# A change to a kernel

A Trainium2 kernel in raw Bass. Each change is traced through the code before it is run; then its result is given, and at the end why.

## The inputs

The reference program's inputs, by name, type and shape:

~~~text
x: float32 [2, 1024, 256]
ctx_1024: float32 [2, 77, 256]
L0_attn_g1: float32 [256]
L0_attn_Wq: float32 [1024, 256]
L0_attn_Wkv: float32 [128, 256]
L0_attn_Wout: float32 [256, 1024]
L0_attn_g2: float32 [256]
L0_xattn_W_q: float32 [256, 256]
L0_xattn_b_q: float32 [256]
L0_xattn_W_k: float32 [256, 256]
L0_xattn_b_k: float32 [256]
L0_xattn_W_v: float32 [256, 256]
L0_xattn_b_v: float32 [256]
L0_xattn_W_out: float32 [256, 256]
L0_xattn_b_out: float32 [256]
L0_ffn_w_router: float32 [256, 4]
L0_ffn_w_v: float32 [4, 256, 2048]
L0_ffn_w_proj: float32 [4, 1024, 256]
~~~

## The kernel

This version passes the check below. Parts that the changes do not touch are left out, as marked.

~~~python
from contextlib import ExitStack
import concourse.bass as bass
from concourse import mybir
F32 = mybir.dt.float32
F32R = mybir.dt.float32r
I32 = mybir.dt.int32
ACT = mybir.ActivationFunctionType
ALU = mybir.AluOpType
AX = mybir.AxisListType
P = 128
BATCH, SEQ, DIM = 2, 1024, 256
TOKENS = BATCH * SEQ
TILES = TOKENS // P
TPB = SEQ // P
CH = DIM // P
HEADS, DH = 16, 64
GROUPS = 4
HPG = HEADS // GROUPS
QKV = HEADS * DH + 2 * DH
NQ = 3
QB = QKV // NQ
HPB = QB // DH
CTX, CPAD = 77, 80
XH, XD = 16, 16
HK = XH * CPAD
HKC = HK // P
SB = 4 * CPAD
EXP, HID = 4, 1024
SORTED = TOKENS // P + EXP - 1
ROW = DIM + 1
EPS = 1e-5
SIM_SCALE = 16.0
NEG = -1e30
RING = 4
KV = TPB + 2
XS = 4
WB = 3
STAGES = [
    ("xattn_out", 0, -3, 0.00), ("heads_out", 3, -1, 0.02), ("z2_turn", 0, -2, 0.04),
    ("q_turn", 0, 1, 0.06), ("q_turn", 1, 1, 0.09), ("out_turn", 0, -1, 0.12), ("out_turn", 1, -1, 0.14),
    ("x2_logits", 0, -3, 0.15), ("q_turn", 2, 1, 0.17), ("norm_x", 0, 2, 0.19),
    ("q_turn", 3, 1, 0.21), ("q_turn", 4, 1, 0.23),
    ("heads_out", 0, 0, 0.26), ("out_proj", 0, -1, 0.27), ("z_turn", 0, 2, 0.30),
    ("scores", 0, -2, 0.33), ("scores", 1, -2, 0.37), ("xa_norm", 0, -1, 0.39),
    ("scores", 2, -2, 0.41), ("scores", 3, -2, 0.45),
    ("qkv", 0, 2, 0.48), ("x1_stats", 0, -1, 0.50), ("heads_out", 1, 0, 0.51), ("qkv", 1, 2, 0.53),
    ("probs_exp", 0, -2, 0.55), ("qkv", 2, 2, 0.57), ("z2_norm", 0, -1, 0.59), ("qkv_squares", 0, 2, 0.61),
    ("probs_sum", 0, -2, 0.63), ("qkv_sums", 0, 2, 0.66), ("probs_norm", 0, -2, 0.69),
    ("heads_out", 2, 0, 0.76), ("q_norm", 0, 2, 0.80), ("probs_turn", 0, -2, 0.83),
    ("q_high", 0, 2, 0.86), ("probs_turn", 1, -2, 0.88), ("q_low", 0, 2, 0.92), ("probs_turn", 2, -2, 0.94),
]
READER = {
    "z_turn": ["act"], "qkv": ["act"] * 3, "q_turn": ["act", "dve", "act", "dve", "act"],
    "heads_out": ["dve"] * 4, "out_turn": ["act"] * 2, "out_proj": ["dve"], "z2_turn": ["act"],
    "scores": ["dve"] * 4, "probs_turn": ["act", "dve", "act"], "xattn_out": ["dve"],
}
LN = 4
AHEAD = 3
LATER = {"pe": 0, "dve": 2, "act": 3, "pool": 3}
IDLE_POSITIONS = 8
MIN_POSITIONS = 4
FIRST_SLOT, LAST_SLOT = -2, TILES - 1 + 3
def plan_steps():
    steps, start = [], []
    for t in range(TILES):
        for g in range(GROUPS):
            start.append(len(steps))
            steps += [(t, g, j) for j in range(t % TPB + 1)]
    start.append(len(steps))
    return steps, start
def plan_side(start, freed):
    positions, side = [], []
    counts = {e: sum(1 for q, _ in freed if q == e) for e in ("act", "dve")}
    for slot in range(FIRST_SLOT, LAST_SLOT + 1):
        if 0 <= slot < TILES:
            own = range(start[GROUPS * slot], start[GROUPS * (slot + 1)])
            ks = []
            for n, k in enumerate(own):
                ks += [k] + [None] * (max(len(own), MIN_POSITIONS) * (n + 1) // len(own) - len(ks) - 1)
        else:
            ks = [None] * IDLE_POSITIONS
        here = [[] for _ in ks]
        for name, part, shift, at in sorted(STAGES, key=lambda s: s[3]):
            t = slot + shift
            if not 0 <= t < TILES:
                continue
            job = None
            if name in READER:
                e = READER[name][part]
                counts[e] += 1
                job = len(freed)
                freed.append((e, counts[e]))
            here[int(at * len(ks))].append((name, part, t, job))
        positions += ks
        side += here
    return positions, side
def build(nc, x, wqkv_t, wout_t, g1, g2, ctx_t, xwq, xwk_t, xwv_t, xwout_t, biases, xbout,
          wr_t, w_v, w_proj, out):
    steps, group_start = plan_steps()
    N_STEPS = len(steps)
    setup = [("kv", m) for m in range(4)]
    for b in range(BATCH):
        setup += [("g", b, c, n) for c in range(CH) for n in range(4)]
        setup += [("bias", b, n) for n in range(4)]
        setup += [("v", b, n) for n in range(HKC)]
    freed = []
    for s in setup:
        e = "dve" if s[0] == "kv" else "act"
        freed.append((e, 1 + sum(1 for q, _ in freed if q == e)))
    positions, side = plan_side(group_start, freed)
    group_end = {group_start[n + 1] - 1: n for n in range(len(group_start) - 1)}
    job_of = {(name, part, t): job for here in side for name, part, t, job in here}
    N_SIDE = len(freed)
    x_rows = x.rearrange("(t p) d -> p t d", p=P)
    with ExitStack() as keep:
        def sem(name):
            return keep.enter_context(nc.semaphore(name))
        def sb(ctx, name, shape, dt=F32):
            return ctx.enter_context(nc.sbuf_tensor(name, shape, dt))
        under = ExitStack()
        fz = sb(under, "fz", [P, DIM])
        fzh = sb(under, "fzh", [P, CH, P], F32R)
        fzl = sb(under, "fzl", [P, CH, P], F32R)
        gate = sb(under, "gate", [P, 2, HID])
        hT = sb(under, "hT", [P, HID // P, P])
        under.close()
        xall = sb(keep, "xall", [P, TILES, ROW])
        ident = sb(keep, "ident", [P, P])
        half = sb(keep, "half", [P, HEADS + 2])
        logits = sb(keep, "logits", [P, TILES, EXP])
        pos_i = sb(keep, "pos_i", [P, TILES], I32)
        expert_i = sb(keep, "expert_i", [P, SORTED + 1], I32)
        tri = sb(keep, "tri", [P, P])
        ones = sb(keep, "ones", [P, P])
        pad_row = sb(keep, "pad_row", [P, ROW])
        idnum = sb(keep, "idnum", [P, TILES], I32)
        early = ExitStack()
        wqkv = sb(early, "wqkv", [P, CH, QKV])
# ... lines 139 to 143 left out
        G = [sb(early, f"G{b}", [P, CH, HK]) for b in range(BATCH)]
        BI = [sb(early, f"BI{b}", [P, HK], F32R) for b in range(BATCH)]
        VP = [sb(early, f"VP{b}", [P, HKC, DIM]) for b in range(BATCH)]
# ... lines 147 to 161 left out
        kvT = sb(temp, "kvT", [P, 4, BATCH, CPAD])
        own = sb(temp, "own", [P, 8, CPAD])
        kbd = sb(temp, "kbd", [P, CH, 8, CPAD])
        vbd = sb(temp, "vbd", [P, CH, 8, CPAD])
# ... lines 166 to 234 left out
        S = [keep.enter_context(nc.psum_tensor(f"S{n}", [P, 512], F32)) for n in range(AHEAD)]
        O = [keep.enter_context(nc.psum_tensor(f"O{n}", [P, 512], F32)) for n in range(2)]
        W = [keep.enter_context(nc.psum_tensor(f"W{n}", [P, 512], F32)) for n in range(WB)]
        HT = [W[2], S[2]]
        sorted_rows = nc.dram_tensor("sorted_rows", [SORTED * P, ROW], F32, kind="Internal").ap()
# ... lines 240 to 249 left out
        act_freed = sem("act_freed")
        dve_freed = sem("dve_freed")
        own_ok = sem("own_ok")
        bd_ready = sem("bd_ready")
# ... lines 254 to 324 left out
        def freed_wait(eng, job):
            if job >= WB:
                who, n = freed[job - WB]
                eng.wait_ge(act_freed if who == "act" else dve_freed, n)
        def store(pool, n):
            pool.wait_ge(res_ready, n + 1)
            pool.indirect_dma_start(out=out, out_offset=bass.IndirectOffsetOnAxis(
                ap=xs[:, n % XS, DIM:ROW].bitcast(I32), axis=0), in_=res[:, n % 2, :], in_offset=None,
                bounds_check=TOKENS - 1, oob_is_err=False).then_inc(stored[n % 2], 16)
        def program(engine):
            for n in range(len(positions) + LATER[engine]):
                k = positions[n] if n < len(positions) else None
                m = n - LATER[engine]
                yield k, side[m] if m >= 0 else []
        def freed_count(name, part, t):
            return freed[job_of[name, part, t]][1]
        def job_count(name, part, t):
            return job_of[name, part, t] + 1
# ... lines 343 to 373 left out
        def _(pool):
            nc.gpsimd.memset(ident[:], 0.0).then_inc(consts, 1)
            nc.gpsimd.memset(tri[:], 1.0).then_inc(consts, 1)
            nc.gpsimd.memset(own[:], 1.0).then_inc(consts, 1)
            nc.gpsimd.memset(rowm[:], 0.0).then_inc(consts, 1)
            nc.gpsimd.memset(half[:], -0.5).then_inc(consts, 1)
# ... lines 380 to 385 left out
            nc.gpsimd.affine_select(out=tri[:], in_=tri[:], compare_op=ALU.is_gt, fill=0.0, base=0,
                                    pattern=[[1, P]], channel_multiplier=-1).then_inc(consts, 1)
            nc.gpsimd.affine_select(out=own[:], in_=own[:], compare_op=ALU.is_ge, fill=0.0, base=0,
                                    pattern=[[-XD, 8], [0, CPAD]], channel_multiplier=1).then_inc(own_ok, 1)
            for n in range(2):
                nc.gpsimd.affine_select(out=rowm[:, n:n + 1], in_=rowm[:, n:n + 1], compare_op=ALU.not_equal,
                                        fill=1.0, base=-n, pattern=[[0, 1]], channel_multiplier=1).then_inc(consts, 1)
            pool.wait_ge(own_ok, 1)
            nc.gpsimd.affine_select(out=own[:], in_=own[:], compare_op=ALU.is_ge, fill=0.0, base=XD - 1,
                                    pattern=[[XD, 8], [0, CPAD]], channel_multiplier=-1).then_inc(own_ok, 1)
            nc.gpsimd.iota(xall[:, :, DIM:ROW].bitcast(I32), pattern=[[P, TILES], [0, 1]], base=0,
# ... lines 397 to 411 left out
            def root():
                nonlocal n_root
                n_root += 1
                pool.wait_ge(ln_step, n_root)
                if n_root > LN:
                    pool.wait_ge(ln_step, n_root)
                nc.gpsimd.tensor_tensor(rs2[:, n_root % LN, :], ri2[:, n_root % LN, :], half[:, 0:1], ALU.pow).then_inc(ln_root, 1)
            for k, stages in program("pool"):
                if k is not None and steps[k][2] == steps[k][0] % TPB:
                    pool.wait_ge(p_ready, k + 1)
                    blk = pr[:, k % RING, :].rearrange("p (h q) -> p h q", h=HPG)
                    nc.gpsimd.affine_select(out=blk, in_=blk, compare_op=ALU.is_ge, fill=0.0, base=0,
                                            pattern=[[0, HPG], [1, P]], channel_multiplier=-1).then_inc(masked, 1)
                for name, part, t, job in stages:
                    if name == "qkv_sums":
                        pool.wait_ge(ssc_ready, t + 1)
                        if t >= 1:
                            pool.wait_ge(qn_ready, t)
                        nc.gpsimd.tensor_tensor(rn[:, 0:HEADS + 1], ssc[:, 0:HEADS + 1], half[:, 0:HEADS + 1],
                                                ALU.pow).then_inc(rn_ready, 1)
                    elif name == "q_low":
                        pool.wait_ge(qhi_ready, t + 1)
                        pool.wait_ge(qlo_ready, t + 1)
                        if t >= KV:
                            pool.wait_ge(pv_done, group_start[GROUPS * TPB * ((t - KV) // TPB + 1)])
                        vs = t % KV
                        nc.gpsimd.tensor_copy(vhi[:, vs, 0:DH], qhl[:, HEADS + 1, 0, :].bitcast(F32)).then_inc(v_ready, 1)
                        nc.gpsimd.tensor_copy(vlo[:, vs, 0:DH], qhl[:, HEADS + 1, 1, :].bitcast(F32)).then_inc(v_ready, 1)
                    elif name == "out_proj":
                        root()
                    elif name == "xa_norm":
                        pool.wait_ge(xa_ready, t + 1)
                        nc.gpsimd.tensor_tensor(xa[:], xa[:], g2b[:], ALU.mult).then_inc(xa_step, 1)
                        pool.wait_ge(xa_step, t + 1)
                        nc.gpsimd.tensor_tensor(xall[:, t, 0:DIM], xall[:, t, 0:DIM], xa[:], ALU.add)\
                            .then_inc(x1_ready, 1)
                    elif name == "x1_stats":
                        root()
                    elif name == "z2_norm":
                        pool.wait_ge(z2_ready, t + 1)
                        nc.gpsimd.tensor_tensor(xall[:, t, 0:DIM], xall[:, t, 0:DIM], boutb[:], ALU.add)\
                            .then_inc(x1b_ready, 1)
                    elif name == "probs_norm":
                        pool.wait_ge(rsm_ready, t + 1)
                        nc.gpsimd.tensor_tensor(sc[:], sc[:], rsm[:].unsqueeze(2).broadcast_to([P, XH, CPAD]),
                                                ALU.mult).then_inc(pn_ready, 1)
                    elif name == "xattn_out":
                        root()
            pool.wait_ge(pad_out, 16 * SORTED)
# ... lines 461 to 464 left out
            for t in range(TILES):
                pool.indirect_dma_start(out=sorted_rows, out_offset=bass.IndirectOffsetOnAxis(ap=pos_i[:, t:t + 1], axis=0),
                                        in_=xall[:, t, :], in_offset=None).then_inc(scattered, 16)
            for n in range(SORTED):
                pool.wait_ge(f_step, n + 1)
# ... lines 470 to 477 left out
        def _(act):
            def carry_off(G_):
                act.wait_ge(pv_done, group_start[G_ + 1])
                if G_ >= 2:
                    act.wait_ge(rl_ready, G_ - 1)
                nc.scalar.copy(oT[0:DH + 1, G_ % 2, :], O[G_ % 2][0:DH + 1, :]).then_inc(ot_ready, 1)
            act.dma_start(wqkv[:], wqkv_t.rearrange("(c p) n -> p c n", p=P)).then_inc(w_in, 16)
            act.dma_start(g1c[:], g1).then_inc(w_in, 16)
            for job, s in enumerate(setup):
                if s[0] == "kv":
                    continue
# ... lines 489 to 493 left out
                elif s[0] == "bias":
                    _, b, n = s
                    if b > 0 and n == 0:
                        act.wait_ge(bias_step, 5 * b)
                    nc.scalar.copy(braw[:, n * SB:(n + 1) * SB], w[:, 0:SB]).then_inc(act_freed, 1)
                else:
                    _, b, n = s
                    nc.scalar.copy(VP[b][:, n, :], w[:, 0:DIM]).then_inc(act_freed, 1)
            for n, (k, stages) in enumerate(program("act")):
                if k is not None:
                    act.wait_ge(s_ready, k + 1)
                    if k >= RING:
                        act.wait_ge(pl_ready, k - RING + 1)
                    nc.scalar.activation(pr[:, k % RING, :], S[k % AHEAD][:], ACT.Exp, scale=SIM_SCALE)\
                        .then_inc(p_ready, 1)
                if 0 <= n - AHEAD < len(positions) and positions[n - AHEAD] in group_end:
                    carry_off(group_end[positions[n - AHEAD]])
                for name, part, t, job in stages:
                    if name == "z_turn":
                        act.wait_ge(side_ready, job + 1)
                        if t >= 1:
                            act.wait_ge(side_ready, job_count("qkv", 2, t - 1))
                        nc.scalar.copy(zT[:].rearrange("p c n -> p (c n)"), W[job % WB][:, 0:DIM]).then_inc(act_freed, 1)
                    elif name == "qkv":
                        act.wait_ge(side_ready, job + 1)
                        if t >= 1 and part == 0:
                            act.wait_ge(qn_ready, t)
                            act.wait_ge(sq_ready, t)
                        nc.scalar.copy(qraw[:, part * QB:(part + 1) * QB], W[job % WB][:, 0:QB]).then_inc(act_freed, 1)
                    elif name == "qkv_squares":
                        act.wait_ge(act_freed, freed_count("qkv", 2, t))
                        if t >= 1:
                            act.wait_ge(ss_ready, t)
                        nc.scalar.activation(sq[:], qraw[:], ACT.Square).then_inc(sq_ready, 1)
                    elif name == "q_high":
                        act.wait_ge(qn_ready, t + 1)
                        if t >= 1:
                            act.wait_ge(side_ready, job_count("q_turn", 4, t - 1))
                            act.wait_ge(v_ready, 2 * t)
                            act.wait_ge(kdup_ready, 2 * t)
                        nc.scalar.copy(qhl[:, :, 0, :], qn[:]).then_inc(qhi_ready, 1)
                    elif name == "q_turn" and part in (0, 2):
                        act.wait_ge(side_ready, job + 1)
                        if t >= 2:
                            act.wait_ge(s_ready, group_start[GROUPS * (t - 1)])
                        nc.scalar.copy(qT[t % 2][:, 4 * part:4 * part + 4, :].rearrange("p h q -> p (h q)"),
                                       W[job % WB][:]).then_inc(act_freed, 1)
                    elif name == "q_turn" and part == 4:
                        act.wait_ge(side_ready, job + 1)
                        if t >= KV:
                            act.wait_ge(s_ready, group_start[GROUPS * TPB * ((t - KV) // TPB + 1)])
                        nc.scalar.copy(kT[:, t % KV].rearrange("p a k -> p (a k)"), W[job % WB][:, 0:2 * P])\
                            .then_inc(act_freed, 1)
                    elif name == "out_turn":
                        act.wait_ge(side_ready, job + 1)
                        if t >= 1 and part == 0:
                            act.wait_ge(side_ready, job_count("out_proj", 0, t - 1))
                        nc.scalar.copy(onT[:, 4 * part:4 * part + 4, :].rearrange("p c q -> p (c q)"), W[job % WB][:])\
                            .then_inc(act_freed, 1)
                    elif name == "z2_turn":
                        act.wait_ge(side_ready, job + 1)
                        if t >= 1:
                            act.wait_ge(side_ready, job_count("scores", 3, t - 1))
                        nc.scalar.copy(z2T[:].rearrange("p c n -> p (c n)"), W[job % WB][:, 0:DIM]).then_inc(act_freed, 1)
                    elif name == "probs_exp":
                        act.wait_ge(sc_ready, t + 1)
                        nc.scalar.activation(sc[:], sc[:], ACT.Exp).then_inc(pe_ready, 1)
                    elif name == "probs_turn" and part != 1:
                        act.wait_ge(side_ready, job + 1)
                        if t >= 1 and part == 0:
                            act.wait_ge(side_ready, job_count("xattn_out", 0, t - 1))
                        c = min(4, HKC - 4 * part)
                        nc.scalar.copy(pT[:, 4 * part:4 * part + c, :].rearrange("p c q -> p (c q)"),
                                       W[job % WB][:, 0:c * P]).then_inc(act_freed, 1)
            act.wait_ge(act_freed, max(n for e, n in freed if e == "act"))
            act.wait_ge(pe_ready, TILES)
            act.wait_ge(qhi_ready, TILES)
# ... lines 571 to 574 left out
            def rows_high(n):
                act.wait_ge(f_turn, n + 1)
                if n >= 1:
                    act.wait_ge(up_ready, 2 * n)
                nc.scalar.copy(fzh[:].rearrange("p c n -> p (c n)"), W[0][:, 0:DIM]).then_inc(fzh_ready, 1)
            def hidden_out(n):
                for c in range(2):
                    act.wait_ge(h_turned, 2 * n + c + 1)
                    if n >= 1 and c == 0:
                        act.wait_ge(down_ready, n)
                    nc.scalar.copy(hT[:, 4 * c:4 * c + 4, :].rearrange("p c q -> p (c q)"), HT[c][:]).then_inc(hT_ready, 1)
# ... lines 586 to 598 left out
        def _(dve):
# ... lines 600 to 602 left out
            def own_step(ins):
                nonlocal n_self
                n_self += 1
                ins.then_inc(ln_self, 1)
                dve.wait_ge(ln_self, n_self)
            def root_of(src):
                nonlocal n_ln
                n_ln += 1
                n = n_ln % LN
                own_step(nc.vector.bn_stats(st2[:], src))
                own_step(nc.vector.bn_aggr(mv2[:, n, :], st2[:]))
                if n_ln > LN:
                    dve.wait_ge(ln_root, n_ln - LN)
                nc.vector.tensor_scalar(ri2[:, n, :], mv2[:, n, 1:2], EPS, None, ALU.add).then_inc(ln_step, 1)
            def normed(out_, src):
                nonlocal n_used
                n_used += 1
                dve.wait_ge(ln_root, n_used)
                return nc.vector.tensor_scalar(out_, src, mv2[:, n_used % LN, 0:1], rs2[:, n_used % LN, :],
                                               ALU.subtract, ALU.mult)
# ... lines 623 to 637 left out
            for c in range(CH):
                nc.vector.tensor_scalar(wqkv[:, c, :], wqkv[:, c, :], g1c[:, c:c + 1], None, ALU.mult).then_inc(wq_scaled, 1)
            dve.wait_ge(wk_in, 16 * 6)
            for m in range(CH):
                nc.vector.tensor_copy(bqb[:, m, :], bcol[:, 0, m:m + 1].broadcast_to([P, P])).then_inc(bd_ready, 1)
            for m in range(4):
                dve.wait_ge(side_ready, m + 1)
                src = W[m % WB][:, 0:BATCH * CTX].rearrange("p (b k) -> p b k", b=BATCH)
                nc.vector.tensor_scalar(kvT[:, m, :, 0:CTX], src, bcol[:, 1 + m // CH, m % CH:m % CH + 1],
                                        0.25 if m < CH else 1.0, ALU.add, ALU.mult).then_inc(dve_freed, 1)
            dve.wait_ge(dve_freed, 4)
            dve.wait_ge(own_ok, 2)
            dve.wait_ge(consts, 14)
            for b in range(BATCH):
                if b > 0:
                    dve.wait_ge(side_ready, 4 + 22 * b)
                for m in range(CH):
                    for dst, src in ((kbd, m), (vbd, CH + m)):
                        nc.vector.tensor_tensor(dst[:, m], own[:], kvT[:, src, b, :].unsqueeze(1).broadcast_to([P, 8, CPAD]),
                                                ALU.mult).then_inc(bd_ready, 1)
                dve.wait_ge(act_freed, 22 * b + 12)
# ... lines 659 to 664 left out
                dve.wait_ge(bias_step, 5 * b + 3)
                nc.vector.tensor_scalar(blo[:], blo[:], rowm[:, 1:2], None, ALU.mult).then_inc(bias_step, 1)
                dve.wait_ge(bias_step, 5 * b + 4)
                nc.vector.scalar_tensor_tensor(out=BI[b][:], in0=bhi[:].bitcast(F32), scalar=rowm[:, 0:1], in1=blo[:],
                                               op0=ALU.mult, op1=ALU.add).then_inc(bias_step, 1)
            nc.vector.tensor_scalar(pick[:], ones[:], rowm[:, 0:1], rowm[:, 1:2], ALU.mult, ALU.add).then_inc(bias_step, 1)
            dve.wait_ge(bias_step, 5 * BATCH + 1)
            dve.wait_ge(side_ready, len(setup))
            dve.wait_ge(act_freed, len(setup) - 4)
            nc.vector.memset(vhi[:, :, DH:DH + 2].bitcast(F32), 1.0).then_inc(dconst, 1)
            nc.vector.memset(vlo[:, :, DH:DH + 2].bitcast(F32), 0.0).then_inc(dconst, 1)
            dve.wait_ge(rstd_ok, 1)
            diag = 0
            for k, stages in program("dve"):
                if k is not None:
                    t, _, j = steps[k]
                    if j == t % TPB:
                        diag += 1
                        dve.wait_ge(masked, diag)
                    else:
                        dve.wait_ge(p_ready, k + 1)
                    if k >= RING:
# ... lines 687 to 690 left out
                                            ALU.subtract).then_inc(pl_ready, 1)
                for name, part, t, job in stages:
                    if name == "norm_x":
                        if t >= 2:
                            dve.wait_ge(side_ready, job_count("z_turn", 0, t - 2))
                        nc.vector.tensor_scalar(z[t % 2][:], xall[:, t, 0:DIM], mv[:, t, 0:1], rstd[:, t:t + 1],
                                                ALU.subtract, ALU.mult).then_inc(z_ready, 1)
                    elif name == "qkv_sums":
                        dve.wait_ge(sq_ready, t + 1)
                        if t >= 1:
                            dve.wait_ge(ssc_ready, t)
                        nc.vector.tensor_reduce(ss[:], sq[:].rearrange("p (h d) -> p h d", d=DH), AX.X, ALU.add)\
                            .then_inc(ss_ready, 1)
                        dve.wait_ge(ss_ready, t + 1)
                        if t >= 1:
                            dve.wait_ge(rn_ready, t)
                        nc.vector.tensor_tensor(ssc[:], ss[:], floor[:], ALU.max).then_inc(ssc_ready, 1)
                    elif name == "q_norm":
                        dve.wait_ge(rn_ready, t + 1)
                        if t >= 1:
                            dve.wait_ge(qhi_ready, t)
                            dve.wait_ge(qlo_ready, t)
                        nc.vector.tensor_tensor(qn[:], qraw[:].rearrange("p (h d) -> p h d", d=DH),
                                                rn[:].unsqueeze(2).broadcast_to([P, HEADS + 2, DH]), ALU.mult)\
                            .then_inc(qn_ready, 1)
                    elif name == "q_low":
                        dve.wait_ge(qhi_ready, t + 1)
                        nc.vector.tensor_tensor(qhl[:, :, 1, :], qn[:], qhl[:, :, 0, :].bitcast(F32), ALU.subtract)\
                            .then_inc(qlo_ready, 1)
                        dve.wait_ge(qlo_ready, t + 1)
                        for n in range(2):
                            nc.vector.tensor_copy(kdup[:, n], qhl[:, HEADS, n, :].bitcast(F32).unsqueeze(1).broadcast_to([P, 2, DH]))\
                                .then_inc(kdup_ready, 1)
                    elif name == "q_turn" and part in (1, 3):
                        dve.wait_ge(side_ready, job + 1)
                        if t >= 2:
                            dve.wait_ge(s_ready, group_start[GROUPS * (t - 1)])
                        nc.vector.tensor_copy(qT[t % 2][:, 4 * part:4 * part + 4, :].rearrange("p h q -> p (h q)"),
                                              W[job % WB][:]).then_inc(dve_freed, 1)
                    elif name == "probs_turn" and part == 1:
                        dve.wait_ge(side_ready, job + 1)
                        nc.vector.tensor_copy(pT[:, 4:8, :].rearrange("p c q -> p (c q)"), W[job % WB][:]).then_inc(dve_freed, 1)
                    elif name == "heads_out":
                        dve.wait_ge(side_ready, job + 1)
                        src = W[job % WB][:, 0:HPG * (DH + 1)].rearrange("p (h d) -> p h d", d=DH + 1)
                        nc.vector.reciprocal(rl[:], src[:, :, DH]).then_inc(rl_ready, 1)
                        dve.wait_ge(rl_ready, GROUPS * t + part + 1)
                        if t >= 2 and part == 0:
                            dve.wait_ge(side_ready, job_count("out_turn", 1, t - 2))
                        nc.vector.tensor_tensor(
                            on[t % 2][:, part * DIM:(part + 1) * DIM].rearrange("p (h d) -> p h d", d=DH),
                            src[:, :, 0:DH], rl[:].unsqueeze(2).broadcast_to([P, HPG, DH]), ALU.mult)\
                            .then_inc(dve_freed, 1)
                    elif name == "out_proj":
                        dve.wait_ge(side_ready, job + 1)
                        if t >= 1:
                            dve.wait_ge(xa_ready, t)
                        nc.vector.tensor_copy(xc[:], W[job % WB][:, 0:DIM]).then_inc(dve_freed, 1)
                        dve.wait_ge(dve_freed, freed[job][1])
                        root_of(xc[:])
                    elif name == "xa_norm":
                        if t >= 1:
                            dve.wait_ge(x1_ready, t)
                        normed(xa[:], xc[:]).then_inc(xa_ready, 1)
                    elif name == "x1_stats":
                        dve.wait_ge(x1_ready, t + 1)
                        root_of(xall[:, t, 0:DIM])
                    elif name == "z2_norm":
                        if t >= 1:
                            dve.wait_ge(side_ready, job_count("z2_turn", 0, t - 1))
                        normed(z2[:], xall[:, t, 0:DIM]).then_inc(z2_ready, 1)
                    elif name == "scores":
                        dve.wait_ge(side_ready, job + 1)
                        if t >= 1 and part == 0:
                            dve.wait_ge(side_ready, job_count("probs_turn", 2, t - 1))
                        src = W[job % WB][:, 0:SB].rearrange("p (h k) -> p h k", k=CPAD)
                        nc.vector.tensor_reduce(mx[:, 4 * part:4 * part + 4], src, AX.X, ALU.max).then_inc(mx_ready, 1)
                        dve.wait_ge(mx_ready, 4 * t + part + 1)
                        nc.vector.tensor_tensor(sc[:, 4 * part:4 * part + 4, :], src,
                                                mx[:, 4 * part:4 * part + 4].unsqueeze(2).broadcast_to([P, 4, CPAD]),
                                                ALU.subtract).then_inc(dve_freed, 1)
                        if part == 3:
                            dve.wait_ge(dve_freed, freed[job][1])
                            dve.sem_inc(sc_ready, 1)
                    elif name == "probs_sum":
                        dve.wait_ge(pe_ready, t + 1)
                        nc.vector.tensor_reduce(sm[:], sc[:], AX.X, ALU.add).then_inc(sm_ready, 1)
                        dve.wait_ge(sm_ready, t + 1)
                        if t >= 1:
                            dve.wait_ge(pn_ready, t)
                        nc.vector.reciprocal(rsm[:], sm[:]).then_inc(rsm_ready, 1)
                    elif name == "xattn_out":
                        dve.wait_ge(side_ready, job + 1)
                        dve.wait_ge(x1b_ready, t + 1)
                        nc.vector.tensor_tensor(xall[:, t, 0:DIM], xall[:, t, 0:DIM], W[job % WB][:, 0:DIM], ALU.add)\
                            .then_inc(dve_freed, 1)
                        dve.wait_ge(dve_freed, freed[job][1])
                        dve.sem_inc(x2_ready, 1)
                        root_of(xall[:, t, 0:DIM])
                    elif name == "x2_logits":
                        normed(z3[:], xall[:, t, 0:DIM]).then_inc(z3_ready, 1)
                        dve.wait_ge(z3_ready, t + 1)
# ... lines 793 to 798 left out
            def r(ins):
                nonlocal n_r
                n_r += 1
                ins.then_inc(route, 1)
                dve.wait_ge(route, n_r)
            dve.wait_ge(act_done, 1)
            dve.wait_ge(pe_done, 1)
            r(nc.vector.tensor_reduce(best[:], logits[:], AX.X, ALU.max))
            r(nc.vector.tensor_tensor(eq[:], logits[:], best[:].unsqueeze(2).broadcast_to([P, TILES, EXP]), ALU.is_equal))
            r(nc.vector.memset(left[:], 1.0))
# ... lines 809 to 812 left out
            N_OH = n_r
# ... lines 814 to 817 left out
            for t in range(TILES):
                r(nc.vector.tensor_tensor(base[:, t + 1, :], base[:, t, :], tot[:, t, :], ALU.add))
            r(nc.vector.tensor_scalar(cnt_i[:], base[:, TILES, :], float(P - 1), None, ALU.add))
            r(nc.vector.tensor_scalar(cnt_s[:], cnt_i[:], 7, None, ALU.arith_shift_right))
            r(nc.vector.tensor_copy(cnt_f[:], cnt_s[:]))
            r(nc.vector.memset(end[:, 0:1], 0.0))
            for e in range(EXP):
                r(nc.vector.tensor_tensor(end[:, e + 1:e + 2], end[:, e:e + 1], cnt_f[:, e:e + 1], ALU.add))
            r(nc.vector.tensor_scalar(off[:], end[:, 0:EXP], float(P), None, ALU.mult))
            r(nc.vector.tensor_tensor(rank[:], base[:, 0:TILES, :], W[0][:, 0:TILES * EXP].rearrange("p (t e) -> p t e", e=EXP), ALU.add))
            r(nc.vector.tensor_tensor(rank[:], rank[:], off[:].unsqueeze(1).broadcast_to([P, TILES, EXP]), ALU.add))
# ... lines 829 to 832 left out
            r(nc.vector.tensor_copy(tnum[:], tnum_i[:]))
            r(nc.vector.tensor_scalar(ecmp[:], tnum[:], end[:, 1:2], None, ALU.is_ge))
            for e in range(1, EXP - 1):
                r(nc.vector.scalar_tensor_tensor(out=ecmp[:], in0=tnum[:], scalar=end[:, e + 1:e + 2], in1=ecmp[:],
# ... lines 837 to 840 left out
            def f(ins):
                nonlocal n_f
                n_f += 1
                ins.then_inc(f_self, 1)
                dve.wait_ge(f_self, n_f)
# ... lines 846 to 849 left out
            def norm_rows(n):
                src = xs[:, n % XS, 0:DIM]
                dve.wait_ge(xs_in[n % XS], 16 * (n // XS + 1))
                f(nc.vector.bn_stats(fst[:], src))
                f(nc.vector.bn_aggr(fmv[:], fst[:]))
                nc.vector.tensor_scalar(fri[:], fmv[:, 1:2], EPS, None, ALU.add).then_inc(f_step, 1)
                dve.wait_ge(f_root, n + 1)
                if n >= 1:
                    dve.wait_ge(f_turn, n)
                nc.vector.tensor_scalar(fz[:], src, fmv[:, 0:1], frs[:], ALU.subtract, ALU.mult).then_inc(fz_ready, 1)
            def rows_low(n):
                dve.wait_ge(fzh_ready, n + 1)
                nc.vector.tensor_tensor(fzl[:].rearrange("p c n -> p (c n)"), W[0][:, 0:DIM],
                                        fzh[:].rearrange("p c n -> p (c n)").bitcast(F32), ALU.subtract)\
                    .then_inc(fzT_ready, 1)
            def add_rows(n):
                dve.wait_ge(down_ready, n + 1)
                if n >= 2:
                    dve.wait_ge(stored[n % 2], 16 * (n // 2))
                nc.vector.tensor_tensor(res[:, n % 2, :], xs[:, n % XS, 0:DIM], W[1][:, 0:DIM], ALU.add)\
                    .then_inc(res_ready, 1)
# ... lines 871 to 886 left out
        def _(pe):
            pe.wait_ge(wk_in, 16 * 6)
            pe.wait_ge(consts, 14)
            for job, s in enumerate(setup):
                freed_wait(pe, job)
                w = W[job % WB]
                if s[0] == "kv":
                    m = s[1]
                    wt = wk if m < CH else wv
                    for c in range(CH):
                        mm = nc.tensor.matmul(w[:, 0:BATCH * CTX], wt[:, c, (m % CH) * P:(m % CH + 1) * P], ctxs[:, c, :],
# ... lines 898 to 904 left out
                elif s[0] == "bias":
                    _, b, n = s
                    mm = nc.tensor.matmul(w[:, 0:SB], bqb[:, n // 2, :],
                                          kbd[:, n // 2, 4 * (n % 2):4 * (n % 2) + 4, :].rearrange("p h k -> p (h k)"),
                                          start=True, stop=True)
                else:
                    _, b, n = s
                    m, cc = n // 5, n % 5
# ... lines 913 to 919 left out
            def scores_of(k):
                t, g, j = steps[k]
                if k >= AHEAD:
                    pe.wait_ge(p_ready, k - AHEAD + 1)
                if g == 0 and j == 0:
                    pe.wait_ge(act_freed, freed_count("q_turn", 4, t))
                    pe.wait_ge(dve_freed, freed_count("q_turn", 3, t))
                ks = (t - t % TPB + j) % KV
                q = qT[t % 2][:, HPG * g:HPG * (g + 1), :].rearrange("p h q -> p (h q)")
                nc.tensor.matmul(S[k % AHEAD][:], kT[:, ks, 0, :], q, start=True, stop=False)
                nc.tensor.matmul(S[k % AHEAD][:], kT[:, ks, 1, :], q, start=False, stop=True).then_inc(s_ready, 1)
            def values_of(k):
                t, g, j = steps[k]
                G_ = GROUPS * t + g
# ... lines 934 to 946 left out
            for k, stages in program("pe"):
                if k == 0:
                    for n in range(AHEAD):
                        scores_of(n)
                if k is not None:
                    values_of(k)
                    if k + AHEAD < N_STEPS:
                        scores_of(k + AHEAD)
                for name, part, t, job in stages:
                    b = t // TPB
                    if name == "z_turn":
                        pe.wait_ge(z_ready, t + 1)
                        freed_wait(pe, job)
                        for c in range(CH):
                            mm = nc.tensor.transpose(W[job % WB][:, c * P:(c + 1) * P], z[t % 2][:, c * P:(c + 1) * P], ident[:])
                        mm.then_inc(side_ready, 1)
                    elif name == "qkv":
                        pe.wait_ge(act_freed, freed_count("z_turn", 0, t))
                        freed_wait(pe, job)
                        for c in range(CH):
                            mm = nc.tensor.matmul(W[job % WB][:, 0:QB], zT[:, c, :], wqkv[:, c, part * QB:(part + 1) * QB],
                                                  start=c == 0, stop=c == CH - 1)
                        mm.then_inc(side_ready, 1)
                    elif name == "q_turn":
                        pe.wait_ge(qlo_ready, t + 1)
                        pe.wait_ge(kdup_ready, 2 * (t + 1))
                        freed_wait(pe, job)
                        for h in range(4 if part < 4 else 2):
                            src = qhl[:, 4 * part + h].bitcast(F32) if part < 4 else kdup[:, h]
                            mm = nc.tensor.transpose(W[job % WB][:, h * P:(h + 1) * P], src.rearrange("p a d -> p (a d)"),
                                                     ident[:])
                        mm.then_inc(side_ready, 1)
                    elif name == "heads_out":
                        pe.wait_ge(ot_ready, GROUPS * t + part + 1)
                        freed_wait(pe, job)
                        for h in range(HPG):
                            mm = nc.tensor.transpose(W[job % WB][:, h * (DH + 1):(h + 1) * (DH + 1)],
                                                     oT[0:DH + 1, (GROUPS * t + part) % 2, h * P:(h + 1) * P],
                                                     ident[0:DH + 1, 0:DH + 1])
                        mm.then_inc(side_ready, 1)
                    elif name == "out_turn":
                        pe.wait_ge(dve_freed, freed_count("heads_out", 3, t))
                        freed_wait(pe, job)
                        for c in range(4):
                            mm = nc.tensor.transpose(W[job % WB][:, c * P:(c + 1) * P],
                                                     on[t % 2][:, (4 * part + c) * P:(4 * part + c + 1) * P], ident[:])
                        mm.then_inc(side_ready, 1)
                    elif name == "out_proj":
                        pe.wait_ge(act_freed, freed_count("out_turn", 1, t))
                        freed_wait(pe, job)
                        for c in range(8):
                            mm = nc.tensor.matmul(W[job % WB][:, 0:DIM], onT[:, c, :], wout[:, c, :], start=c == 0, stop=c == 7)
                        mm.then_inc(side_ready, 1)
                    elif name == "z2_turn":
                        pe.wait_ge(z2_ready, t + 1)
                        freed_wait(pe, job)
                        for c in range(CH):
                            mm = nc.tensor.transpose(W[job % WB][:, c * P:(c + 1) * P], z2[:, c * P:(c + 1) * P], ident[:])
                        mm.then_inc(side_ready, 1)
                    elif name == "scores":
                        pe.wait_ge(act_freed, freed_count("z2_turn", 0, t))
                        freed_wait(pe, job)
                        w = W[job % WB][:, 0:SB]
# ... lines 1010 to 1013 left out
                        mm.then_inc(side_ready, 1)
                    elif name == "probs_turn":
                        pe.wait_ge(pn_ready, t + 1)
                        pn = sc[:].rearrange("p h k -> p (h k)")
# ... lines 1018 to 1021 left out
                        mm.then_inc(side_ready, 1)
                    elif name == "xattn_out":
                        pe.wait_ge(act_freed, freed_count("probs_turn", 2, t))
                        pe.wait_ge(dve_freed, freed_count("probs_turn", 1, t))
                        freed_wait(pe, job)
                        for c in range(HKC):
# ... lines 1028 to 1038 left out
            def turn_rows(n):
                pe.wait_ge(fz_ready, n + 1)
                if n >= 1:
                    pe.wait_ge(fzT_ready, n)
                for c in range(CH):
                    mm = nc.tensor.transpose(W[0][:, c * P:(c + 1) * P], fz[:, c * P:(c + 1) * P], ident[:])
                mm.then_inc(f_turn, 1)
            def up(n):
# ... lines 1047 to 1050 left out
                for part, banks in ((0, S[0:2]), (1, O)):
                    for q in range(2):
                        if n >= 1:
                            pe.wait_ge(gate_ready if part == 0 else h_ready, 2 * (n - 1) + q + 1)
                        for m, (rows, w, c) in enumerate(passes):
                            at = expert * (CH * 2 * HID) + (c * 2 * HID + part * HID + q * 512)
                            mm = nc.tensor.matmul(banks[q][:], rows[:, c, :], w[:, bass.ds(at, 512)],
                                                  start=m == 0, stop=m == len(passes) - 1)
                    mm.then_inc(up_ready, 1)
                return expert
            def turn_hidden(n):
                pe.wait_ge(h_ready, 2 * n + 2)
                for q in range(2):
                    if n >= 1:
                        pe.wait_ge(hT_ready, 2 * (n - 1) + q + 1)
                    for c in range(4):
                        mm = nc.tensor.transpose(HT[q][:, c * P:(c + 1) * P],
                                                 gate[:, n % 2, (4 * q + c) * P:(4 * q + c + 1) * P], ident[:])
                    mm.then_inc(h_turned, 1)
            def down(n, expert):
                if n >= 1:
                    pe.wait_ge(res_ready, n)
                flat = wps[:].rearrange("p e c n -> p (e c n)")
                for c in range(HID // P):
                    if c % 4 == 0:
                        pe.wait_ge(hT_ready, 2 * n + c // 4 + 1)
                    at = expert * (HID // P * DIM) + c * DIM
                    mm = nc.tensor.matmul(W[1][:, 0:DIM], hT[:, c, :], flat[:, bass.ds(at, DIM)],
                                          start=c == 0, stop=c == HID // P - 1)
                mm.then_inc(down_ready, 1)
            turn_rows(0)
            before = None
            for n in range(SORTED):
                expert = up(n)
# ... lines 1085 to 1092 left out
ONEHOT_STEPS = 10
ROUTE_STEPS = 46
def kernel(**inputs):
# ... lines 1096 to 1100 left out
    arrays = {
# ... lines 1102 to 1110 left out
        "xwout_t": i["L0_xattn_W_out"].T,
        "biases": np.stack([i[f"L0_xattn_b_{w}"].reshape(CH, P).T for w in "qkv"], axis=1),
        "xbout": i["L0_xattn_b_out"],
        "wr_t": i["L0_ffn_w_router"].T,
# ... lines 1115 to 1119 left out
    for name, a in arrays.items():
        a = np.ascontiguousarray(a)
        feed[f"in_{name}"] = a
        args[name] = nc.dram_tensor(f"in_{name}", a.shape, mybir.dt.from_np(a.dtype), kind="ExternalInput").ap()
    out = nc.dram_tensor("out_0", (TOKENS, DIM), F32, kind="ExternalOutput").ap()
# ... lines 1125 to 1128 left out
~~~

## The check

Each version is built for the chip and then run in the instruction-level simulator with its race detector on. The run must end, and the outputs must be finite and agree with the reference within bounds. A version can fail by a data race, a semaphore race, a deadlock, NaN or inf, wrong values, a read of memory that it has not written, or a refusal by the build. The simulator fills memory that was never written with NaN and refuses most reads of bytes that still belong to an earlier tile.

## Change 1, to the kernel above

~~~diff
--- before.py
+++ after.py
@@ -36,18 +36,18 @@
 XS = 4
 WB = 3
 STAGES = [
-    ("xattn_out", 0, -3, 0.00), ("heads_out", 3, -1, 0.02), ("z2_turn", 0, -2, 0.04),
-    ("q_turn", 0, 1, 0.06), ("q_turn", 1, 1, 0.09), ("out_turn", 0, -1, 0.12), ("out_turn", 1, -1, 0.14),
-    ("x2_logits", 0, -3, 0.15), ("q_turn", 2, 1, 0.17), ("norm_x", 0, 2, 0.19),
-    ("q_turn", 3, 1, 0.21), ("q_turn", 4, 1, 0.23),
-    ("heads_out", 0, 0, 0.26), ("out_proj", 0, -1, 0.27), ("z_turn", 0, 2, 0.30),
-    ("scores", 0, -2, 0.33), ("scores", 1, -2, 0.37), ("xa_norm", 0, -1, 0.39),
-    ("scores", 2, -2, 0.41), ("scores", 3, -2, 0.45),
-    ("qkv", 0, 2, 0.48), ("x1_stats", 0, -1, 0.50), ("heads_out", 1, 0, 0.51), ("qkv", 1, 2, 0.53),
-    ("probs_exp", 0, -2, 0.55), ("qkv", 2, 2, 0.57), ("z2_norm", 0, -1, 0.59), ("qkv_squares", 0, 2, 0.61),
-    ("probs_sum", 0, -2, 0.63), ("qkv_sums", 0, 2, 0.66), ("probs_norm", 0, -2, 0.69),
-    ("heads_out", 2, 0, 0.76), ("q_norm", 0, 2, 0.80), ("probs_turn", 0, -2, 0.83),
-    ("q_high", 0, 2, 0.86), ("probs_turn", 1, -2, 0.88), ("q_low", 0, 2, 0.92), ("probs_turn", 2, -2, 0.94),
+    ("heads_out", 3, -1, 0.00), ("probs_turn", 0, -3, 0.02), ("probs_turn", 1, -3, 0.04),
+    ("q_norm", 0, 1, 0.05), ("probs_turn", 2, -3, 0.06), ("z2_turn", 0, -2, 0.08),
+    ("out_turn", 0, -1, 0.10), ("q_high", 0, 1, 0.11), ("out_turn", 1, -1, 0.12), ("q_low", 0, 1, 0.16),
+    ("xattn_out", 0, -3, 0.18), ("norm_x", 0, 2, 0.22), ("heads_out", 0, 0, 0.26),
+    ("out_proj", 0, -1, 0.28), ("z_turn", 0, 2, 0.34),
+    ("scores", 0, -2, 0.36), ("q_turn", 0, 1, 0.38), ("x2_logits", 0, -3, 0.27),
+    ("scores", 1, -2, 0.40), ("q_turn", 1, 1, 0.42), ("scores", 2, -2, 0.44), ("xa_norm", 0, -1, 0.45),
+    ("q_turn", 2, 1, 0.46), ("scores", 3, -2, 0.48), ("q_turn", 3, 1, 0.50), ("heads_out", 1, 0, 0.51),
+    ("q_turn", 4, 1, 0.54), ("x1_stats", 0, -1, 0.56), ("qkv", 0, 2, 0.58), ("probs_exp", 0, -2, 0.60),
+    ("qkv", 1, 2, 0.62), ("probs_sum", 0, -2, 0.65), ("qkv", 2, 2, 0.66), ("z2_norm", 0, -1, 0.68),
+    ("qkv_squares", 0, 2, 0.72), ("heads_out", 2, 0, 0.76), ("qkv_sums", 0, 2, 0.78),
+    ("probs_norm", 0, -2, 0.70),
 ]
 READER = {
     "z_turn": ["act"], "qkv": ["act"] * 3, "q_turn": ["act", "dve", "act", "dve", "act"],
@@ -58,7 +58,7 @@
 AHEAD = 3
 LATER = {"pe": 0, "dve": 2, "act": 3, "pool": 3}
 IDLE_POSITIONS = 8
-MIN_POSITIONS = 4
+MIN_POSITIONS = 12
 FIRST_SLOT, LAST_SLOT = -2, TILES - 1 + 3
 def plan_steps():
     steps, start = [], []
@@ -75,13 +75,20 @@
         if 0 <= slot < TILES:
             own = range(start[GROUPS * slot], start[GROUPS * (slot + 1)])
             ks = []
-            for n, k in enumerate(own):
-                ks += [k] + [None] * (max(len(own), MIN_POSITIONS) * (n + 1) // len(own) - len(ks) - 1)
+            most = len(own) - AHEAD
+            for n, k in enumerate(own[:most]):
+                ks += [k] + [None] * (max(most, MIN_POSITIONS - AHEAD) * (n + 1) // most - len(ks) - 1)
+            ks += own[most:]
         else:
             ks = [None] * IDLE_POSITIONS
         here = [[] for _ in ks]
-        for name, part, shift, at in sorted(STAGES, key=lambda s: s[3]):
-            t = slot + shift
+        placed = []
+        for name, part, shift, at in STAGES:
+            n = int(at * len(ks))
+            if name == "heads_out" and shift == 0 and 0 <= slot < TILES:
+                n = max(n, ks.index(start[GROUPS * slot + part + 1] - 1) + 1)
+            placed.append((n, at, name, part, slot + shift))
+        for n, at, name, part, t in sorted(placed):
             if not 0 <= t < TILES:
                 continue
             job = None
@@ -90,7 +97,7 @@
                 counts[e] += 1
                 job = len(freed)
                 freed.append((e, counts[e]))
-            here[int(at * len(ks))].append((name, part, t, job))
+            here[n].append((name, part, t, job))
         positions += ks
         side += here
     return positions, side
@@ -733,6 +740,8 @@
                     elif name == "heads_out":
                         dve.wait_ge(side_ready, job + 1)
                         src = W[job % WB][:, 0:HPG * (DH + 1)].rearrange("p (h d) -> p h d", d=DH + 1)
+                        if part > 0 or t > 0:
+                            dve.wait_ge(dve_freed, freed_count("heads_out", (part - 1) % GROUPS, t if part else t - 1))
                         nc.vector.reciprocal(rl[:], src[:, :, DH]).then_inc(rl_ready, 1)
                         dve.wait_ge(rl_ready, GROUPS * t + part + 1)
                         if t >= 2 and part == 0:
~~~

### Trace

1. The hunks, in order.
 - STAGES: new fractions. `q_norm`, `q_high`, `q_low` go from shift 2 to shift 1, and `probs_turn` 0-2 from -2 to -3. This touches qn, qhl, kdup, vhi/vlo, sc, pT and the order of jobs on the three W banks.
 - `MIN_POSITIONS` 4 to 12: length of short slots.
 - `plan_side` first part: padding goes only among the first `len(own) - AHEAD` steps, and the last three stay dense.
 - `plan_side` second part: `placed` is sorted by (n, at), and `heads_out` parts 0-2 are pushed behind their group's end.
 - `here[n].append`: the list index.
 - DVE `heads_out`: a wait on `dve_freed` before `rl` is rewritten.

2. Slot lengths. With own=4 (t=0, 8), `most`=1, so `ks` is k0, eight None, then three steps: length 12, steps at 0, 9, 10, 11. With own=8, `most`=5 and cumulative lengths are 9*(n+1)//5 = 1, 3, 5, 7, 9, so steps sit at 0, 1, 3, 5, 7, 9, 10, 11. With own=12, `most`=9 and there is no padding; own=32 gives 29+3=32. Idle slots keep 8. Every k appears once and in order.

3. Is `n` ever out of range? Part 2 needs the third group's last step, which always has a whole group after it, so index+1 is at most len-1. Own=4: heads_out 0, 1, 2 go to max(3,1)=3, max(6,10)=10, max(9,11)=11. Own=8: group ends are 1, 5, 9, 11, giving 3, 6, 10. Own=32: ends 7, 15, 23, giving 8, 16, 24. Jobs and `counts` are assigned in this sorted order and all engines walk the same `side`, so each count matches issue order.

4. Does the tile's first score get its q_turn early enough on PE? `scores_of` for the start of tile t+1 is issued at the third-last position of slot t and waits on `freed_count("q_turn", 4, t + 1)`. In length 12 that is position 9; q_turn 4 is at int(.54*12)=6 on PE, read by ACT at index 9, and q_turn 3 (position 6) by DVE at index 8. ACT index 9 first runs the exp of own[1] (own=4) or own[5] (own=8), whose scores PE issued at positions 0 and 3. Length 32 puts q_turn 4 at 17 against 29. Tile 0 uses slot -1, wholly before k=0. This closes by those positions.

5. Can the W ring lock? `freed_wait` makes job j wait for the reader of j-3. The crowded place is position 0 of a length-12 slot: heads_out 3, probs_turn 0, 1, 2, z2_turn. z2_turn on PE waits for probs_turn 0, read by ACT at index 3. ACT there first needs the score of position 3, a step at most three after the last one PE reached, already issued before PE's side work. Then carry_off of position 0 needs `pv_done`, also issued before. Idle slots add both out_turns at position 0, whose readers are again at ACT index 3. No reader needs a later PE position.

6. heads_out and `carry_off`: PE at an end+1 position waits for `ot_ready`, which ACT gives at index end+3. That exp was scored by position end. carry_off(G) waits `rl_ready, G_ - 1`, thus heads_out of G-2. Own=4: group 2 ends at 10 and heads of group 0 are at 3; group 3 ends at 11 and heads of group 1 are at 10. In the next slot, group 4 needs heads 2 at the previous 11. All precede. The rest of `values_of` is left out; its bank reuse is not judged beyond the printed `ot_ready` counts.

7. q chain, tile t: qkv at slot t-2 (.58 to .66), squares .72, sums .78, q_norm at slot t-1 (.05). Is qraw overwritten early? ACT's qkv 0 waits `qn_ready, t`, i.e. q_norm(t-1), at slot t-2 .05, earlier in the same slot. Pool's rn write waits the same `qn_ready, t`. In length 12, sums are at 9 and Pool does the power at index 12, while q_norm is at DVE index 14.
 q_high and q_low both fall at position 1: DVE index 3 waits `qhi_ready` from ACT index 4. ACT there needs `pl_ready` only for steps four back, done by DVE, and carry_off (own=8, end 1) needs heads 2 of the previous tile, done. qhl reuse: q_high(t) waits `side_ready` of q_turn 4 of t-1, `v_ready, 2 * t` and `kdup_ready, 2 * t`; all belong to the slot before.

8. qT and kT. q_turn(t) waits `s_ready, group_start[GROUPS * (t - 1)]`: all scores of t-2, issued by slot t-2, while q_turn is in slot t-1. For t=10 the kT wait is group_start[32], the end of batch 0, issued in slot 7 against slot 9. The Pool wait on `pv_done` for vhi has the same bound.

9. probs one slot later. scores(t) part 0 waits for `probs_turn` 2 of t-1: in slot s, .36 for s-2 against .06 for s-3. probs_turn waits `pn_ready`, raised by Pool for position 8 at index 11 of the slot before (idle: position 5, index 8, index 0 of the next slot). pT part 0 waits for xattn_out of t-1, one slot earlier. Part 1 on DVE has no such wait; does it race with xattn_out(t-1)? Its `side_ready, job + 1` includes that earlier PE job, and the Trainium skill (TensorE: Matmul & The Clock Gate) says matmuls start and complete in program order. Last slot 18 holds t=15 for probs_turn, xattn_out and x2_logits.

10. Layer-norm ring: `n_ln`, `n_used`, `n_root` are counters, so stage order must pair them. Per slot: xattn_out .18, x2_logits .27, out_proj .28, xa_norm .45, x1_stats .56, z2_norm .68. At length 12 the positions are 2, 3, 3, 5, 6, 8; at length 8 they are 1, 2, 2, 3, 4, 5. The tie at 3 is sorted by `at`. Each root is consumed before the next. Pool's root for out_proj at index 6 precedes DVE's xa_norm at index 7; idle gives 5 and 5, and Pool's index 5 waits for nothing beyond. x1_stats (DVE 8) needs xa_norm on Pool at index 8, whose mask precedes its stages.
 Reuse of a ring entry: x1_stats(t)'s entry is rewritten by xattn_out(t), after its `x1b_ready, t + 1`, which follows z2_ready. Closed.

11. The new wait: part 0 of t≥1 waits for part 3 of t-1, at position 0 of the same slot; parts 1-3 for the part before. All are earlier DVE work, so it is satisfiable, and it orders the old `rl` read before the new reciprocal. The Trainium skill (VectorE: DVE Perf Modes) warns that back-to-back Vector ops do not make same-engine dependencies safe, which is what this wait covers.

12. Remaining: sm's rewrite follows `pe_ready`, reached through scores, probs_turn, `pn_ready` and `rsm_ready` of the earlier tile. mx is covered by part 3's `dve_freed` wait. z2 by z2_turn(t-1) at .08; zT, onT, on and xc keep their own waits. The z3 readers are left out and not judged. No tensor grows and no operand is new.

13. Weighing: no cycle and no uncovered reuse was found. The riskiest change is probs_turn and the q chain crossing a slot border; `job_count("probs_turn", 2, t - 1)` and `qn_ready, t` close them. The residual risk is a tight wait in the unseen lines. The forecast is a pass.

Verdict before the run: it passes the check (chance of passing: 82 in 100).

### Result

The version passed the check.

## Why change 1 passed

A near version deadlocked:

~~~text
DeadlockException: Deadlock detected!
simulate(): machine quiescent with 17 timeline(s) still parked — deadlock:
  core 0 I-189: parked on SemWait { wait: SyncWait { sync_type: semaphore, id: 131, ant_name: Some("p_ready"), wait_mode: sem_ge_imm, wait_value: Some(2), wait_reg: None }, receive_overhead_ns: 35 }
  core 0 I-3080: parked on SemWait { wait: SyncWait { sync_type: semaphore, id: 110, ant_name: Some("side_ready"), wait_mode: sem_ge_imm, wait_value: Some(68), wait_reg: None }, receive_overhead_ns: 7 }
[cut]
~~~

From that version to this one (the hunks that bear on the fault; 3 others are left out):

~~~diff
--- before.py
+++ after.py
@@ -59,5 +59,5 @@
 LATER = {"pe": 0, "dve": 2, "act": 3, "pool": 3}
 IDLE_POSITIONS = 8
-MIN_POSITIONS = 16
+MIN_POSITIONS = 12
 FIRST_SLOT, LAST_SLOT = -2, TILES - 1 + 3
 def plan_steps():
@@ -83,6 +83,11 @@
             ks = [None] * IDLE_POSITIONS
         here = [[] for _ in ks]
-        for name, part, shift, at in sorted(STAGES, key=lambda s: s[3]):
-            t = slot + shift
+        placed = []
+        for name, part, shift, at in STAGES:
+            n = int(at * len(ks))
+            if name == "heads_out" and shift == 0 and 0 <= slot < TILES:
+                n = max(n, ks.index(start[GROUPS * slot + part + 1] - 1) + 1)
+            placed.append((n, at, name, part, slot + shift))
+        for n, at, name, part, t in sorted(placed):
             if not 0 <= t < TILES:
                 continue
@@ -93,5 +98,5 @@
                 job = len(freed)
                 freed.append((e, counts[e]))
-            here[int(at * len(ks))].append((name, part, t, job))
+            here[n].append((name, part, t, job))
         positions += ks
         side += here
~~~

The place most easily broken is `heads_out` with shift 0: PE waits `ot_ready` for a group that PE itself must first finish in `values_of`. The line that keeps it right is `n = max(n, ks.index(start[GROUPS * slot + part + 1] - 1) + 1)`.

In the near version tile 0 has length 16, with steps at positions 0, 13, 14 and 15. `heads_out` 1 falls at int(.51*16) = 8, five positions before step 1, the end of its group. PE parks on `ot_ready` 2, whose `carry_off` waits `pv_done` for step 1, which lies behind PE's parked wait. The body of `values_of` is left out.

The message fits. Setup has 48 jobs, slot -2 adds 4 and slot -1 adds 9, so slot 0 starts at job 61. `heads_out` 0, `z_turn` and `q_turn` 0 to 3 take 61 to 66, and `heads_out` 1 is job 67. Its DVE reader waits `side_ready` 68, as I-3080 does. I-189 on `p_ready` 2 is likely Pool's mask for step 1.

Length 12 alone would not help: position 6 against step 1 at 9 (not run). The push gives 10. The rule comes from the code: a PE job that needs a group's values must stand behind that group's last step on PE.

On a chip. No chip run of this version is shown, and a pass in the simulator leaves that open.

The trace in hindsight. The cause was reached. Steps 3 and 6 decided it: pushed positions 3, 10, 11 and 3, 6, 10, 8, 16, 24 recount correctly, and `ot_ready` is met on ACT at end+3.

Step 4 is false for tile 8 in "whose scores PE issued at positions 0 and 3": own[1] is scored at step k-3, in the previous slot; position 0 holds only for tile 0, through the starting loop.

Step 10 is false for t=0 in "x1_stats(t)'s entry is rewritten by xattn_out(t)": it is the second root, and the sixth, `out_proj` of tile 2, rewrites it. It is false for t=15 too: only two roots, `xattn_out` of tiles 14 and 15, follow that one, so no root rewrites its entry. Its conclusion stands.

Step 11 reads the skill page too widely: the page speaks of a same-engine read after a write, while the new wait orders a write to `rl` after a read.

Step 6 left the unseen bank waits of `values_of` unjudged; the pass settles that for the simulator.

To carry over. When stages are placed by fractions of a slot whose steps are padded or bunched, compute for the shortest slot, on the issuing engine, whether each stage that waits on a step's result stands behind that step.
